# A change to a kernel

A Trainium2 kernel in Tile. Each change is traced through the code before it is run; then its result is given, and at the end why.

## The inputs

The reference program's inputs, by name, type and shape:

~~~text
x: float32 [4, 1024, 1024]
ctx_1024: float32 [4, 1024, 512]
L0_xattn_Wq: float32 [128, 512]
L0_xattn_bq: float32 [128]
L0_xattn_Wk: float32 [128, 512]
L0_xattn_bk: float32 [128]
L0_ffn_gate_w: float32 [8, 1024]
L0_ffn_w1: float32 [8, 704, 1024]
L0_ffn_w2: float32 [8, 1024, 704]
L0_ffn_w3: float32 [8, 704, 1024]
L0_ffn_sw1: float32 [704, 1024]
L0_ffn_sw2: float32 [1024, 704]
L0_ffn_sw3: float32 [704, 1024]
L0_ffn_expert_bias: float32 [8]
~~~

## The kernel

This version passes the check below. Parts that the changes do not touch are left out, as marked.

~~~python
import itertools
from contextlib import ExitStack
import concourse.bass as bass
import concourse.bass_types as bass_types
import concourse.tile as tile
from concourse import mybir
from concourse._compat import with_exitstack
F32 = mybir.dt.float32
BF16 = mybir.dt.bfloat16
I32 = mybir.dt.int32
AF = mybir.ActivationFunctionType
ALU = mybir.AluOpType
AX = mybir.AxisListType
PSUM = bass.MemoryType.PSUM
DRAM = bass.MemoryType.DRAM
P = 128
B, S, D = 4, 1024, 1024
C = 512
T = B * S
NT = T // P
HID = 704
E = 8
KC = D // P
CC = C // P
CH = CC // 2
NF = HID // P
TAIL = HID - NF * P
FC = NF + 1
W13 = 2 * HID
G = 2
SLOT = 512
NQ = SLOT // P
NS = 2 * T // SLOT + E - 1
NJ = T // SLOT
EPS = 1e-5
LEAST = 32
ROW = D + 32
EARLY = 5
_WIDTHS = dict(ident=P, tri=P, ones=P, before=E * E, upto=E * E, region=E, expert=E, full=NJ,
               slot=NS, part=1, token=NT, half=1)
_AT, CONSTS = {}, 0
for _k, _w in _WIDTHS.items():
    _AT[_k] = (CONSTS, CONSTS + _w)
    CONSTS += _w
def _bc(ap, axis, shape):
    return ap.unsqueeze(axis).to_broadcast(shape)
@with_exitstack
def xattn_moe_kernel(ctx: ExitStack, tc: tile.TileContext, x, ctxT, wqT, wkT, bqk, gwT, ebias,
                     w13, w2, w2t, sw13, sw2, sw2t, consts, out):
    nc = tc.nc
    dram = ctx.enter_context(tc.tile_pool(name="dram", bufs=1, space=DRAM))
    w13b = dram.tile([E * P, KC * W13], BF16, name="w13b")
    w2b = dram.tile([E * P, NF * D], BF16, name="w2b")
    w2tb = dram.tile([E * TAIL, D], BF16, name="w2tb")
    xrows = nc.dram_tensor("xrows", (E * T, ROW // 2), I32, kind="Internal").ap()
    x2d = [dram.tile([2 * P, D], F32, name=f"x2d_{i}") for i in range(NT // 2)]
    xtd = dram.tile([NT // 2, P, KC, 2 * P], F32, name="xtd")
    cp = ctx.enter_context(tc.tile_pool(name="cp", bufs=1))
    con = cp.tile([P, CONSTS], F32, name="con")
    def const(k):
        return con[:, _AT[k][0] : _AT[k][1]]
    ident = const("ident")
    trib, onesb = (cp.tile([P, P], BF16, name=f"{k}b") for k in ("tri", "ones"))
    before = const("before").rearrange("p (i j) -> p i j", j=E)
    count = cp.tile([P, NT + 1, E], F32, name="count")
    nc.vector.memset(count[:, 0, :], 0.0)
    li = cp.tile([P, NS, NQ], I32, name="li")
    wi = cp.tile([P, NS], I32, name="wi")
    wti = cp.tile([P, NS], I32, name="wti")
    width = cp.tile([P, NS, 1 + NQ], I32, name="width")
    beyond = cp.tile([P, NS, NQ], I32, name="beyond")
    tokens_of = [cp.tile([P, NQ], I32, name=f"toks_{i}") for i in range(NS)]
    listed = [dram.tile([P, D], BF16, name=f"listed_{i}") for i in range(NS * NQ)]
    xturned = [dram.tile([P, KC, SLOT], BF16, name=f"xturned_{i}") for i in range(NS)]
    places = bass_types.dram_disjoint_views(xrows, 2 * NT)
    transposes = ctx.enter_context(ExitStack())
    ps_t = transposes.enter_context(tc.tile_pool(name="ps_t", bufs=2, space=PSUM))
# ... lines 78 to 80 left out
    def pool(stack, name, bufs=1, side="left"):
        return stack.enter_context(
            tc.tile_pool(name=name, bufs=bufs, side=side, reuse_waits="tile"))
    def whole(ap):
        return ap
    def matmuls(pp, w, xT, blocks=KC, part=whole, start=True):
        for c in range(blocks):
            nc.tensor.matmul(part(pp), w(c), part(xT(c)), start=start and c == 0,
                             stop=c == blocks - 1, skip_group_check=not start)
        return pp
    def upwards(w, xT, hT, bank, hp, tail, n, part=whole, sp=None):
        def of(f):
            return matmuls(next(bank), lambda c: w[:, c, f * P : (f + 1) * P], xT, part=part)
# ... lines 94 to 97 left out
        for f in range(NF):
            pa, pb = of(f), of(NF + f)
            sg = (sp or hp).tile([P, SLOT], F32, tag="sg", name=f"sg_{n}_{f}", bufs=2)
# ... lines 101 to 104 left out
    def block(s):
        cur["xb"] = xb = cps[1].tile([P, 2, KC, 2 * P], F32, tag="xb", name=f"xb_{s}")
        nc.sync.dma_start(xb.rearrange("p u c k -> p u (c k)"),
                          xtd[2 * s : 2 * (s + 1)].rearrange("u p c k -> p u (c k)"))
    def of_two(ap):
        return ap.rearrange("p (u v t) -> p u v t", u=2, v=2)
    def two_tails(pt, hT, hp, n):
        pv, hv = of_two(pt), of_two(hT[:, NF, :])
        st = hp.tile([P, 2, P], F32, tag="st", name=f"st_{n}")
        sv = hp.tile([TAIL, 2, P], F32, tag="sv", name=f"sv_{n}")
        nc.scalar.activation(st[:TAIL], pv[:TAIL, :, 0, :], AF.Silu)
        nc.scalar.activation(st[TAIL:], pv[:TAIL, :, 1, :], AF.Silu)
        nc.scalar.copy(sv, pv[TAIL:, :, 0, :])
        nc.vector.tensor_tensor(hv[:TAIL, :, 0, :], st[:TAIL], sv, ALU.mult)
        nc.vector.tensor_tensor(hv[TAIL:, :, 1, :], st[TAIL:], pv[TAIL:, :, 1, :], ALU.mult)
    def differences(eng, one, a11, a12, a21, a22, low, rows):
        tt = eng.tensor_tensor
        if rows:
            tt(one[0], a21, a22, ALU.add)
            tt(one[1], one[0], a11, ALU.subtract)
            tt(one[2], a12, one[1], ALU.subtract)
            tt(low, a11, a21, ALU.subtract)
        else:
            tt(one[0], a12, a11, ALU.subtract)
            tt(one[1], a22, one[0], ALU.subtract)
            tt(one[2], a21, one[1], ALU.subtract)
            tt(low, a22, a12, ALU.subtract)
    def shared_up(s):
        xb = cur["xb"]
        cur["hT"] = hT = cps[1].tile([P, FC, SLOT], F32, tag="hT", name=f"hTc_{s}")
        return xb, hT
    def first_up(sp):
        xb, hT = shared_up(0)
        return upwards(sw13_sb, lambda c: xb[:, :, c, :], hT,
                       (bank(f"pu_{i}") for i in itertools.count()), cps[1], two_tails, "c0", sp=sp)
    def seven(a, b, pa, pb, pc_, blocks, between):
        a11, a12, a22, s1, s2, s4, s3 = a
        b11, b21, b22, t1, t2, t4, t3 = b
# ... lines 143 to 146 left out
        matmuls(pa, s2, t2, blocks, start=False)
# ... lines 148 to 150 left out
        matmuls(pa, s3, t3, blocks, start=False)
        between(4)
        matmuls(pc_, s4, b22, blocks, start=False)
        between(5)
        matmuls(pa, a22, t4, blocks, start=False)
# ... lines 156 to 159 left out
    HALF, KH, M = KC // 2, NF // 2, NF * P
    SQ = P // 4
    LT = S // P
    with ExitStack() as a:
# ... lines 164 to 172 left out
        def psum(name, bufs):
            return ps_a.enter_context(tc.tile_pool(name=name, bufs=bufs, space=PSUM))
        def pieces(experts):
            for e in experts:
                rows = slice(e * P, (e + 1) * P)
                for c in range(KC):
                    cols = slice(c * W13, (c + 1) * W13)
                    h, c = divmod(c, HALF)
                    src = w13[e * P + c * SQ : e * P + (c + 1) * SQ]
                    nc.gpsimd.dma_start(
                        w13b[rows, cols].rearrange("(j f) n -> j f n", j=4),
                        src.rearrange("f (j h n) -> j h f n", j=4, h=2)[:, h], max_dma_last_dim=8192)
                    yield
                for f in range(NF):
                    cols = slice(f * D, (f + 1) * D)
                    nc.gpsimd.dma_start(w2b[rows, cols], w2[rows, cols], max_dma_last_dim=8192)
                    yield
                tails = slice(e * TAIL, (e + 1) * TAIL)
                nc.gpsimd.dma_start(w2tb[tails, :], w2t[tails, :], max_dma_last_dim=8192)
                yield
        def convert(e):
            for _ in pieces((e,)):
                pass
        converting = pieces(range(EARLY))
        def transposed(dsts, src, n, second=None):
            for h, dst in enumerate(dsts):
                pt = ps_t.tile([P, HALF, P], F32, tag="pt", name=f"pt_{n}_{h}")
                for j in range(HALF):
                    c = h * HALF + j
                    nc.tensor.transpose(pt[:, j, :], src[:, c * P : (c + 1) * P], ident)
                if h and second:
                    nc.vector.tensor_copy(dst, pt)
                else:
                    nc.scalar.copy(dst, pt)
        def statistics(src, n):
            st = sm.tile([P, 2, 6], F32, tag="st", name=f"st_{n}")
            for h in range(2):
                nc.vector.bn_stats(st[:, h, :], src[:, h * 512 : (h + 1) * 512])
            mv = sm.tile([P, 2], F32, tag="mv", name=f"mv_{n}")
            nc.vector.bn_aggr(mv, st.rearrange("p h s -> p (h s)"))
            rn = sm.tile([P, 2], F32, tag="rn", name=f"rn_{n}", bufs=12)
            nc.gpsimd.tensor_scalar(rn[:, :1], mv[:, 1:], EPS, None, ALU.add)
            nc.gpsimd.tensor_tensor(rn[:, :1], rn[:, :1], const("half"), ALU.pow)
            nc.gpsimd.tensor_scalar(rn[:, 1:], mv[:, :1], rn[:, :1], -1.0, ALU.mult, ALU.mult)
            return rn
        qs, ks, aTs, ats, es = {}, {}, {}, {}, {}
        def queries(b):
            qs[b] = p1.tile([P, S], F32, tag="qT", name=f"qT_{b}")
            ks[b] = p1.tile([P, S], F32, tag="kT", name=f"kT_{b}")
            return half_queries(b)
        def to_turn(b):
            aTs[b] = (p3 if b % 2 else p1).tile([P, KC, S], F32, tag="aT", name=f"aT_{b}", bufs=1)
        contexts = {}
        def load_context(b, k, i):
            contexts[k, i] = p1.tile([P, CH, 256], F32, tag=f"ct{i}", name=f"ct_{b}_{k}_{i}", bufs=2)
            nc.sync.dma_start(contexts[k, i],
                              ctxT[b, :, i * CH : (i + 1) * CH, k * 256 : (k + 1) * 256])
        def ask_contexts(b, ks):
            for k, i in itertools.product(ks, range(2)):
                load_context(b, k, i)
        def half_queries(b):
            for h in range(2):
                pq = ps_e.tile([P, 2, 2, 256], F32, tag="pe", name=f"pq_{b}_{h}")
# ... lines 236 to 255 left out
        def energies(b, m):
            es[m] = pe = ps_e.tile([P, 2, 512], F32, tag="pe", name=f"pe_{b}_{m}")
            for h in range(2):
                nc.tensor.matmul(pe[:, h, :], qs[b][:, m * P : (m + 1) * P],
                                 ks[b][:, h * 512 : (h + 1) * 512], start=True, stop=True)
            nm = sm.tile([P, 1], F32, tag="nm", name=f"nm_{b}_{m}")
            nc.vector.tensor_reduce(nm, pe, AX.XY, ALU.max, negate=True)
            return nm
        def softmax(b, m, nm):
            at = p1.tile([P, S], F32, tag="at", name=f"at_{b}_{m}", bufs=2)
            su = sm.tile([P, 1], F32, tag="su", name=f"su_{b}_{m}")
            nc.scalar.activation(at, es.pop(m).rearrange("p h n -> p (h n)"), AF.Exp, bias=nm,
                                 accum_out=su)
            ats[b, m] = at, su
        def scaled(b, m, on_scalar):
            at, su = ats[b, m]
            rc = sm.tile([P, 1], F32, tag="rc", name=f"rc_{b}_{m}")
            nc.vector.reciprocal(rc, su)
            if on_scalar:
                nc.scalar.mul(at, at, rc)
            else:
                nc.vector.tensor_scalar_mul(at, at, rc)
        def turned(b, m, second=None):
            aT = aTs[b][:, :, m * P : (m + 1) * P]
            transposed([aT[:, :HALF], aT[:, HALF:]], ats.pop((b, m))[0], f"a{b}_{m}", second)
        def quarters(b):
            aT = aTs[b]
            return [aT[:, k * HALF : (k + 1) * HALF, h * 512 : (h + 1) * 512]
                    for k, h in ((0, 0), (0, 1), (1, 0), (1, 1))]
        t_sums = {}
        def first_sums(b, part):
            if b not in t_sums:
                t_sums[b] = [p4.tile([P, HALF, 512], F32, tag=f"t{i}", name=f"t{i}_{b}")
                             for i in range(2)]
            cols = slice(part * 256, (part + 1) * 256)
            b11, b12, _, b22 = (q[:, :, cols] for q in quarters(b))
            one, two = (t[:, :, cols] for t in t_sums[b])
            nc.vector.tensor_tensor(one, b12, b11, ALU.subtract)
            nc.vector.tensor_tensor(two, b22, one, ALU.subtract)
        def third_sum(b):
            _, two, four = t_sums[b]
            nc.vector.tensor_tensor(four, quarters(b)[2], two, ALU.subtract)
        def fourth_sum(b):
            b12, b22 = quarters(b)[1::2]
            nc.vector.tensor_tensor(b12, b22, b12, ALU.subtract)
        xin, xqs, xTs, x1s, norms = {}, {}, {}, {}, {}
        def load(g):
            x1 = p2.tile([P, D], F32, tag="x1", name=f"x1_{g}", bufs=7)
            nc.sync.dma_start(x1, x[g * P : (g + 1) * P, :])
            xin[g] = x1
        def load_quarters(g):
            xqs[g] = xq = p4.tile([P, 4, D // 4], F32, tag="xq", name=f"xq_{g}", bufs=2)
            quarters_of(xq, x[g * P : (g + 1) * P, :])
        def quarters_of(dst, src):
            src = src.rearrange("(i a) (j f) -> j a i f", a=SQ, j=4)
            for j in range(4):
                nc.sync.dma_start(dst[j * SQ : (j + 1) * SQ], src[j])
        def tokens(g):
            xTs[g] = [p3.tile([P, HALF, P], F32, tag=f"x{g % 2}{h}", name=f"xT_{g}_{h}",
                              bufs=1 + g % 2 * h)
                      for h in range(2)]
            src = xqs.pop(g).rearrange("p i (h c f) -> p h i c f", h=2, f=SQ)
            for h, dst in enumerate(xTs[g]):
                nc.vector.transpose(dst.rearrange("p c (i a) -> p i c a", a=SQ), src[:, h])
        def first_norm(g):
            x1 = xin.pop(g)
            rn = norms.pop(g)
            nc.scalar.activation(x1, x1, AF.Identity, bias=rn[:, 1:])
            x1s[g] = x1, rn[:, :1]
        def row_sums(g):
            (a11, a12), (a21, a22) = xTs[g], xTs[g + 1]
            one = [p3.tile([P, HALF, P], F32, tag=f"s{i}", name=f"s{i}_{g}", bufs=1)
                   for i in range(3)]
            differences(nc.gpsimd, one, a11, a12, a21, a22, a21, True)
            return a11, a12, a22, *one, a21
        def product(g, b, a, between):
            b11, b12, b21, b22 = quarters(b)
            one, two, four = t_sums[b]
            pa, pb, pc_ = (ps_m.tile([P, 512], F32, tag=k, name=f"{k}_{g}") for k in ("pa", "pb", "pc"))
            adds = ((0, 0, pa), (1, 1, pc_), (0, 1, pa), (0, 0, pb), (1, 1, pa), (0, 1, pc_),
                    (1, 0, pa))
            def then(k):
                v, h, py = adds[k]
                x1, rs = x1s[g + v]
                cols = slice(h * 512, (h + 1) * 512)
                nc.vector.scalar_tensor_tensor(x1[:, cols], py, rs, x1[:, cols], ALU.mult, ALU.add)
                if k == 5:
                    stored(g)
                if k == 6:
                    stored(g + 1)
                between(k)
            seven([lambda c, w=w: w[:, c, :] for w in a],
                  [lambda c, w=w: w[:, c, :] for w in (b11, b21, b22, one, two, four, b12)],
                  pa, pb, pc_, HALF, then)
        def stored(g):
            x1 = x1s[g][0]
            nc.sync.dma_start(x2d[g // 2][g % 2 * P : (g % 2 + 1) * P, :], x1)
            norms[g] = statistics(x1, f"2_{g}")
        ys, ms, xtTs, spreads = {}, {}, {}, {}
        def back(g):
            ys[g] = y = p2.tile([P, 4, D // 4], F32, tag="y", name=f"y_{g}")
            quarters_of(y, x2d[g // 2][g % 2 * P : (g % 2 + 1) * P, :])
        def masked(g):
            ms[g] = m = sm.tile([P, 2, 2, 4], F32, tag="m", name=f"m_{g}", bufs=2)
            for v in range(2):
                nc.vector.tensor_tensor(m[:, v], _bc(quarter, 1, [P, 2, 4]),
                                        _bc(norms[g + v], 2, [P, 2, 4]), ALU.mult)
        def spread(g):
            pt = ps_t.tile([P, 16], F32, tag="pt", name=f"sp_{g}")
            nc.tensor.matmul(pt, fold, ms.pop(g).rearrange("p v r i -> p (v r i)"), start=True,
                             stop=True)
            spreads[g] = sp = sm.tile([P, 2, 2, 4], F32, tag="sp", name=f"sp_{g}", bufs=2)
            nc.vector.tensor_copy(sp.rearrange("p v r i -> p (v r i)"), pt)
        def normed(g):
            v = g % 2
            sp, y = spreads[g - v], ys[g]
            for i in range(4):
                nc.scalar.activation(y[:, i], y[:, i], AF.Identity, bias=sp[:, v, 1, i : i + 1],
                                     scale=sp[:, v, 0, i : i + 1])
        def turn(g):
            v = g % 2
            if v == 0:
                xtTs[g] = p2.tile([P, KC, 2 * P], F32, tag="xtT", name=f"xtT_{g}", bufs=1)
            xtT = xtTs[g - v]
            nc.vector.transpose(
                xtT[:, :, v * P : (v + 1) * P].rearrange("p c (i a) -> p i c a", a=SQ),
                ys.pop(g).rearrange("p i (c f) -> p i c f", f=SQ))
            if v:
                nc.sync.dma_start(xtd[g // 2], xtT)
        def gate_parts(g):
            xtT = xtTs.pop(g)
            gp = ps_t.tile([P, 2 * P], F32, tag="pt", name=f"gp_{g}")
            for r in range(2):
                for j in range(4):
                    nc.tensor.matmul(gp[32 * j : 32 * (j + 1), :], gw_sb[:, 2 * j + r, :],
                                     xtT[:, 2 * j + r, :], start=r == 0, stop=r == 1)
            gs = p2.tile([P, 2 * P], F32, tag="gs", name=f"gs_{g}", bufs=1)
            nc.scalar.copy(gs, gp)
            return gs
        def gate(lg, gs):
            for i in range(G):
                nc.tensor.matmul(lg[:, i, :], gs[:, i * P : (i + 1) * P], sel, start=True, stop=True)
        def exponents(g, lg):
            ex = sm.tile([P, G, E], F32, tag="ex", name=f"ex_{g}")
            nc.scalar.activation(ex, lg, AF.Exp, scale=-1.0)
            return ex
        def route(g, ex):
            full, one = [P, G, E, E], [P, E, E]
            nc.vector.tensor_scalar_add(ex, ex, 1.0)
            sc = sm.tile([P, G, E], F32, tag="sc", name=f"sc_{g}")
            nc.vector.reciprocal(sc, ex)
            sb = sm.tile([P, G, E], F32, tag="sb", name=f"sb_{g}")
            nc.vector.tensor_tensor(sb, sc, _bc(eb_sb, 1, [P, G, E]), ALU.add)
            gt = sm.tile(full, F32, tag="gt", name=f"gt_{g}", bufs=2)
            eq = sm.tile(full, F32, tag="eq", name=f"eq_{g}", bufs=2)
# ... lines 411 to 416 left out
            place = sm.tile([P, G, E], F32, tag="place", name=f"place_{g}")
            nc.vector.tensor_reduce(place, gt, AX.X, ALU.add)
            mask = sm.tile([P, G, E], BF16, tag="mask", name=f"mask_{g}")
            nc.vector.tensor_single_scalar(mask, place, 2.0, ALU.is_lt)
            ss = sm.tile([P, 2, G], F32, tag="ss", name=f"ss_{g}")
            ohs = []
            for k in range(2):
                oh = sm.tile([P, G, E], F32, tag="oh", name=f"oh_{g}_{k}", bufs=4)
                nc.vector.tensor_single_scalar(oh, place, float(k), ALU.is_equal)
                ps = sm.tile([P, G, E], F32, tag="prs", name=f"prs_{g}_{k}")
# ... lines 427 to 430 left out
        def counts(pc_, mask):
            for i, w in enumerate((trib, onesb)):
                nc.tensor.matmul(pc_[:, i].rearrange("p g e -> p (g e)"), w,
                                 mask.rearrange("p g e -> p (g e)"), start=True, stop=True)
        def lists_of(g, pc_, ohs):
# ... lines 436 to 439 left out
            rank = sm.tile([P, G, E], F32, tag="rank", name=f"rank_{g}")
            nc.vector.tensor_tensor(rank, count[:, tiles, :], pc_[:, 0], ALU.add)
            at = sm.tile([P, G, E], F32, tag="rat", name=f"rat_{g}")
            nc.vector.tensor_tensor(at, rank, _bc(const("region"), 1, [P, G, E]), ALU.add)
            tois = []
            for k in range(2):
                pr = sm.tile([P, G, E], F32, tag="pr", name=f"pr_{g}_{k}")
                nc.vector.tensor_tensor(pr, ohs[k], at, ALU.mult)
                to = sm.tile([P, G], F32, tag="to", name=f"to_{g}_{k}")
                nc.vector.tensor_reduce(to, pr, AX.X, ALU.add)
                toi = sm.tile([P, G], I32, tag="toi", name=f"toi_{g}_{k}", bufs=4)
# ... lines 451 to 453 left out
        def weights_of(g, ss):
            made = []
            for i in range(G):
                w = sm.tile([P, 2, 2], F32, tag="w", name=f"w_{g}_{i}", bufs=4)
                nc.vector.tensor_tensor(w, _bc(norms.pop(g + i), 2, [P, 2, 2]),
                                        _bc(ss[:, :, i], 1, [P, 2, 2]), ALU.mult)
                rr = p2.tile([P, 2, ROW], BF16, tag="rr", name=f"rr_{g}_{i}")
                nc.gpsimd.tensor_copy(
                    rr[:, :, D:].bitcast(I32),
                    _bc(const("token")[:, g + i : g + i + 1], 1, [P, 2, (ROW - D) // 2]))
                made.append((w, rr))
            return made
        def weighted(g, w, rr):
            x2 = x1s.pop(g)[0]
            for k in range(2):
                nc.scalar.activation(rr[:, k, :D], x2, AF.Identity, bias=w[:, 1, k : k + 1],
                                     scale=w[:, 0, k : k + 1])
        def scatter(g, tois, rrs):
            for i in range(G):
                for k in range(2):
                    nc.gpsimd.indirect_dma_start(
                        out=places[2 * (g + i) + k],
                        out_offset=bass.IndirectOffsetOnAxis(ap=tois[k][:, i : i + 1], axis=0),
                        in_=rrs[i][1][:, k, :].bitcast(I32), in_offset=None)
        def features(dst, src, blocks):
            n = len(blocks)
            for j in range(4):
                h, c = divmod(blocks[0], HALF)
                nc.sync.dma_start(
                    dst(slice(j * SQ, (j + 1) * SQ), slice(blocks[0], blocks[0] + n)),
                    src[c * SQ : (c + n) * SQ, 2 * j + h, :].rearrange("(c f) n -> f c n", f=SQ))
        wq_sb, wk_sb = ([wp.tile([P, CH, P], F32, name=f"{n}{i}_sb") for i in range(2)]
# ... lines 486 to 491 left out
        bqk_sb = wp.tile([P, 2], F32, name="bqk_sb")
# ... lines 493 to 498 left out
        with tc.manual_schedule(engines=vector_scalar | {mybir.EngineType.SP}):
            ps_e = psum("ps_e", 3)
            for dst, k in ((trib, "tri"), (onesb, "ones")):
                nc.vector.tensor_copy(dst, const(k))
            halves = queries(0)
            next(halves)
# ... lines 505 to 508 left out
            gw_sb = wp.tile([P, KC, 32], F32, name="gw_sb")
# ... lines 510 to 512 left out
            fold = wp.tile([P, P], F32, name="fold")
# ... lines 514 to 518 left out
            quarter = wp.tile([P, 4], F32, name="quarter")
            nc.vector.tensor_reduce(quarter, ident.rearrange("p (j r) -> p j r", j=4), AX.X, ALU.add)
            eb_sb = wp.tile([P, E], F32, name="eb_sb")
# ... lines 522 to 556 left out
            for p in range(NT // 2):
# ... lines 558 to 560 left out
                if g == NT - LT:
                    attention.close()
                    cps.append(pool(shared, "c0"))
                    sw13_sb = cps[0].tile([P, KC, W13], F32, name="sw13_sb")
                def weights_block(c):
                    features(lambda j, c: sw13_sb[j, c], sw13, range(c, c + 1))
                nms = {}
                last = i + 2 == LT and b + 2 < B
                def looked(m):
                    if ahead:
                        nms[m] = energies(b + 1, m)
                def softened(m):
                    if ahead:
                        softmax(b + 1, m, nms[m])
# ... lines 575 to 579 left out
                if i == 0:
                    t_sums[b].append(p3.tile([P, HALF, 512], F32, tag="t4", name=f"t4_{b}", bufs=1))
                def between(k):
                    if 0 < k < NQ + 2:
                        next(converting, None)
                    if k == 0:
# ... lines 586 to 592 left out
                        if p:
                            masked(g - 2)
                        if g + 2 < NT:
                            load(g + 2)
                            load_quarters(g + 2)
                            load_quarters(g + 3)
                    elif k == 1:
                        if p:
                            spread(g - 2)
# ... lines 602 to 610 left out
                    elif k == 2:
                        looked(i + 1)
                        if p > 1:
                            mask, ss, ohs = routing.pop(g - 4)
                            pc_ = ps_s.tile([P, 2, G, E], F32, tag="lg", name=f"pc_{g}")
                            counts(pc_, mask)
                            listing[g - 4] = pc_, ohs
                        softened(i + 1)
                        if p:
                            normed(g - 2)
                        if g + 2 < NT:
                            if i + 4 == LT and b + 2 < B:
                                ask_contexts(b + 2, (0, 1))
                            norms[g + 2] = statistics(xin[g + 2], f"1_{g + 2}")
                        if g + 2 == NT:
                            two_sums.close()
                            cps.append(pool(shared, "c3"))
# ... lines 628 to 671 left out
                    elif k == 6:
                        if p:
                            lg = ps_s.tile([P, G, E], F32, tag="lg", name=f"lg_{g}")
# ... lines 675 to 687 left out
            pc = ctx.enter_context(tc.tile_pool(name="pc", bufs=6, space=PSUM))
            def bank(n):
                return pc.tile([P, 512], F32, tag="pc", name=n)
            c2 = pool(shared, "c2")
            sw2_sb = c2.tile([P, NF, D], F32, name="sw2_sb")
            nc.sync.dma_start(sw2_sb, sw2)
            sw2t_sb = c2.tile([P, D], F32, name="sw2t_sb")
            for k in range(2):
                nc.sync.dma_start(sw2t_sb[k * TAIL : (k + 1) * TAIL], sw2t)
            vs = [c2.tile([P, KH, 512], F32, name=f"vs{i}") for i in range(3)]
            cw = pool(sums, "cw")
            ws = [cw.tile([P, HALF, M], F32, name=f"ws{i}") for i in range(2)]
# ... lines 700 to 704 left out
            def to_lists(g, name, mask, ohs, rrs):
                pc_ = bank(name)[:, : 2 * G * E].rearrange("p (i g e) -> p i g e", i=2, g=G)
                counts(pc_, mask)
                tois = lists_of(g, pc_, ohs)
                for v in range(G):
                    weighted(g + v, *rrs[v])
                scatter(g, tois, rrs)
# ... lines 712 to 731 left out
            for _ in ups:
                pass
    def gather(dst, src, idx, **bound):
        nc.gpsimd.indirect_dma_start(out=dst, out_offset=None, in_=src,
                                     in_offset=bass.IndirectOffsetOnAxis(ap=idx, axis=0), **bound)
    bps = []
    def tables(tb):
        n = count[:, NT, :]
        def summed(dst, shape, in0, in1, op, name):
            pr = tb.tile([P, NT * E], F32, tag="s", name=f"s_{name}")
            a, b = shape[1:]
            pr = pr[:, : a * b].rearrange("p (a b) -> p a b", b=b)
            nc.vector.tensor_tensor(pr, in0, in1, op)
            nc.vector.tensor_reduce(dst, pr, AX.X, ALU.add)
        def small(name, shape=(P, E)):
            return tb.tile(list(shape), F32, name=name)
        tt, ts = nc.vector.tensor_tensor, nc.vector.tensor_scalar
        steps = small("steps", (P, NT))
        ts(steps, const("token"), const("part"), None, ALU.subtract)
        blocks, nsl = small("blocks"), small("nsl")
        summed(blocks, [P, E, NT], _bc(n, 2, [P, E, NT]), _bc(steps, 1, [P, E, NT]), ALU.is_gt,
               "blocks")
        summed(nsl, [P, E, NJ], _bc(n, 2, [P, E, NJ]), _bc(const("full"), 1, [P, E, NJ]), ALU.is_gt,
               "nsl")
        yield
        load_, most, prior = small("load"), small("most", (P, 1)), small("prior")
        pairs_, left = small("pairs", (P, E, E)), small("left", (P, 1))
        for _ in range(E - 1):
            nc.vector.tensor_scalar_max(load_, nsl, 1.0)
            nc.vector.reciprocal(load_, load_)
            tt(load_, load_, blocks, ALU.mult)
            nc.vector.tensor_reduce(most, load_, AX.X, ALU.max)
            ts(load_, load_, most, None, ALU.is_ge)
# ... lines 765 to 787 left out
        sl = tb.tile([P, NS], F32, name="sl")
        nc.vector.tensor_scalar_min(sl, const("slot"), last)
        sh = [P, NS, E]
        es = tb.tile([P, NS], F32, name="es")
        summed(es, sh, _bc(sl, 2, sh), _bc(ends, 1, sh), ALU.is_ge, "es")
        oh = tb.tile(sh, F32, name="ohs")
        nc.vector.tensor_tensor(oh, _bc(es, 2, sh), _bc(const("expert"), 1, sh), ALU.is_equal)
        first = tb.tile([P, NS], F32, name="first")
        summed(first, sh, oh, _bc(starts, 1, sh), ALU.mult, "first")
        nth = tb.tile([P, NS], F32, name="nth")
        nc.vector.tensor_tensor(nth, sl, first, ALU.subtract)
        yield
        cap, at = small("cap", (P, NS)), small("at", (P, NS))
        summed(cap, sh, oh, _bc(each, 1, sh), ALU.mult, "cap")
        nc.vector.tensor_scalar_mul(cap, cap, float(P))
        tt(at, nth, cap, ALU.mult)
        place0 = small("place0", (P, NS))
        nc.vector.scalar_tensor_tensor(place0, es, float(T), at, ALU.mult, ALU.add)
        sq = [P, NS, NQ]
        places0 = small("places0", sq)
        tt(places0, _bc(place0, 2, sq), _bc(const("token")[:, :NQ], 1, sq), ALU.add)
        yield
        held = small("held", (P, NS - 2))
        tt(held, es[:, 2:], es[:, :-2], ALU.is_equal)
        twice = tb.tile([P, 1], F32, name="twice")
        nc.vector.tensor_scalar(twice, const("part"), float(TAIL), -float(TAIL), ALU.is_ge, ALU.mult)
        nc.vector.tensor_tensor(twice, twice, const("part"), ALU.add)
        for dst, many, row in ((wi, P, const("part")), (wti, TAIL, twice)):
            wf = tb.tile([P, NS], F32, name=f"wf{many}")
# ... lines 817 to 821 left out
        rows_n = tb.tile([P, NS], F32, name="rows_n")
        summed(rows_n, sh, oh, _bc(n, 1, sh), ALU.mult, "rows_n")
        tt(rows_n, rows_n, at, ALU.subtract)
        tt(rows_n, rows_n, cap, ALU.min)
        real = tb.tile([P, NS], F32, name="real")
        nc.vector.tensor_tensor(real, const("slot"), sl, ALU.is_equal)
        nc.vector.tensor_tensor(rows_n, rows_n, real, ALU.mult)
        wide = tb.tile([P, NS, 1 + NQ], F32, name="wide")
        nc.vector.tensor_scalar(wide[:, :, 0], rows_n, float(LEAST), float(SLOT), ALU.max, ALU.min)
        for q in range(NQ):
            nc.vector.tensor_scalar(wide[:, :, 1 + q], rows_n, float(q * P), 512.0 - LEAST,
                                    ALU.is_gt, ALU.mult)
        nc.vector.tensor_scalar_add(wide[:, :, 1:], wide[:, :, 1:], float(LEAST))
        nc.vector.tensor_copy(width, wide)
        over = tb.tile([P, NS, NQ], F32, name="over")
        sh = [P, NS, NQ]
        nc.vector.tensor_tensor(over, _bc(const("token")[:, :NQ], 1, sh), _bc(rows_n, 2, sh),
                                ALU.is_ge)
        base, off = small("base", (P, 1)), small("off", sq)
        nc.vector.tensor_scalar_mul(base, es[:, :1], float(T))
        nc.vector.scalar_tensor_tensor(off, places0, base, over, ALU.subtract, ALU.mult)
        tt(places0, places0, off, ALU.subtract)
        nc.vector.tensor_copy(li, places0)
        nc.vector.tensor_scalar_mul(over, over, float(T))
        nc.vector.tensor_copy(beyond, over)
    weights, slots = [], {}
    def fetch_up(s):
        bp = bps[s % 2]
        if s < 2:
            weights.append((bp.tile([P, KC, W13], BF16, name=f"w13_{s}"),
                            bp.tile([P, NF, D], BF16, name=f"w2_{s}"),
                            bp.tile([P, D], BF16, name=f"w2t_{s}")))
        gather(weights[s % 2][0].rearrange("p c n -> p (c n)"), w13b, wi[:, s : s + 1],
               bounds_check=E * P - 1, oob_is_err=False)
    def fetch_down(s):
        gather(weights[s % 2][1].rearrange("p f d -> p (f d)"), w2b, wi[:, s : s + 1],
               bounds_check=E * P - 1, oob_is_err=False)
        gather(weights[s % 2][2], w2tb, wti[:, s : s + 1], bounds_check=E * TAIL - 1,
               oob_is_err=False)
    def fetch_turned(s):
        slots[s] = bt.tile([P, KC, SLOT], BF16, tag="xT", name=f"xTb_{s}")
        nc.sync.dma_start(slots[s], xturned[s])
    def widths(s):
        pe = nc.tensor
        for k in range(1 + NQ):
            many = pe.value_load(width[:1, s, k : k + 1], min_val=LEAST, max_val=SLOT)
            shape = pe.shape_register(k + (1 + NQ) * (s % 2))
            pe.move_shape([shape], [[(1, many)]])
            yield lambda ap, shape=shape: ap.shape_from_register(shape)
    with shared, tc.manual_schedule(engines=vector_scalar | {mybir.EngineType.SP}):
        c1 = pool(ctx, "c1", 1, "right")
        sx = pool(sums, "sx", 1, "right")
        ws.append(sx.tile([P, HALF, M], F32, name="ws2"))
        def up(s):
# ... lines 876 to 878 left out
            for f in range(NF):
# ... lines 880 to 886 left out
                one, two, five = (c1.tile([P, 256], F32, tag=k, name=f"{k}_{s}_{f}", bufs=n)
# ... lines 888 to 914 left out
        def hidden_sums(s):
            hv = cur["hT"][:, : 2 * KH, :].rearrange("p k (u v t) -> p k u v t", u=2, v=2)
            hs = [c1.tile([P, KH, 2, P], F32, tag=f"hs{i}", name=f"hs{i}_{s}") for i in range(4)]
            for u in range(2):
                differences(nc.vector, [h[:, :, u] for h in hs[:3]], hv[:, :KH, u, 0],
                            hv[:, KH:, u, 0], hv[:, :KH, u, 1], hv[:, KH:, u, 1], hs[3][:, :, u],
                            True)
            cur["hs"] = hs
        x2s = {}
        def rows_of(s, u):
            return slice((2 * s + u) * 2 * P, (2 * s + u + 1) * 2 * P)
        def residuals(s):
            for u in range(2):
                x2s[u] = c1.tile([P, 2, D], F32, tag="x2", name=f"x2c_{s}_{u}", bufs=2)
                nc.sync.dma_start(x2s[u], x2d[2 * s + u].rearrange("(v p) d -> p v d", v=2))
        def turns():
            blocks = list(itertools.product(range(NS), range(NQ)))
            gathered, quartered, half = {}, {}, {}
            def ask(n):
                s, q = blocks[n]
                gathered[n] = xg = tr.tile([P, ROW], BF16, tag="xg", name=f"xgt_{n}", bufs=3)
                gather(xg.bitcast(I32), xrows, li[:, s, q : q + 1])
            def listed_out(n):
                s, q = blocks[n]
                xg = gathered.pop(n)
                nc.sync.dma_start(listed[n], xg[:, :D])
                nc.vector.tensor_tensor(tokens_of[s][:, q : q + 1], xg[:, D : D + 2].bitcast(I32),
                                        beyond[:, s, q : q + 1], ALU.bitwise_or)
            def quarters_in(n):
                quartered[n] = xq = tr.tile([P, 4, D // 4], BF16, tag="xq", name=f"xqt_{n}", bufs=3)
                quarters_of(xq, listed[n])
            def turn_block(n):
                s, q = blocks[n]
                h, v = divmod(q, 2)
                if v == 0:
                    half[s, h] = tr.tile([P, KC, 2 * P], BF16, tag="xh", name=f"xh_{n}", bufs=1)
                xh = half[s, h]
                nc.vector.transpose(
                    xh[:, :, v * P : (v + 1) * P].rearrange("p c (i a) -> p i c a", a=SQ),
                    quartered.pop(n).rearrange("p i (c f) -> p i c f", f=SQ))
                if v:
                    nc.sync.dma_start(xturned[s][:, :, h * 2 * P : (h + 1) * 2 * P],
                                      half.pop((s, h)))
            steps = turn_block, quarters_in, listed_out, ask
            for t in range(len(blocks) + 6):
                for step, behind in zip(steps, (6, 4, 2, 0)):
                    if 0 <= t - behind < len(blocks):
                        step(t - behind)
                yield
        def down_pair(s, u, more=None):
            hT, hs = cur["hT"], cur["hs"]
            x2 = x2s.pop(u)
            r = rows_of(s, u)
            t0, t1 = (slice((2 * u + v) * P, (2 * u + v + 1) * P) for v in range(2))
            h0, h1 = slice(0, 512), slice(512, 1024)
            a = [lambda c, k=k, t=t: hT[:, k * KH + c, t] for k, t in ((0, t0), (1, t0), (1, t1))]
            a += [lambda c, h=h: h[:, c, u, :] for h in hs]
            b = [lambda c, v=v: v[:, c] for v in (v11, v21, v22, *vs, v12)]
            pa, pb, pc_, pd = (bank(f"q{k}_{s}_{u}") for k in "abcd")
            def rest(py, t, h, start=False):
                nc.tensor.matmul(py, hT[:, NF - 1, t], sw2_sb[:, NF - 1, h], start=start, stop=True,
                                 skip_group_check=not start)
            def tails(*both):
                for k, (py, t, h) in enumerate(both):
                    k = slice(k * TAIL, (k + 1) * TAIL)
                    nc.tensor.matmul(py, hT[k, NF, t], sw2t_sb[k, h], start=False, stop=True,
                                     skip_group_check=True)
            def add(v, h, py):
                nc.vector.tensor_tensor(x2[:, v, h], x2[:, v, h], py, ALU.add)
            def between(k):
                if k == 0:
                    add(0, h0, pa)
                elif k == 1:
                    add(1, h1, pc_)
                    rest(pd, t1, h1, True)
                elif k == 2:
                    add(0, h1, pa)
                elif k == 3:
                    rest(pb, t0, h0)
                elif k == 4:
                    add(1, h1, pa)
                elif k == 5:
                    rest(pc_, t0, h1)
                    tails((pb, t0, h0), (pd, t1, h1))
                    add(0, h0, pb)
                    add(1, h1, pd)
                else:
                    rest(pa, t1, h0)
                    tails((pc_, t0, h1), (pa, t1, h0))
                    add(0, h1, pc_)
                    add(1, h0, pa)
                if s > 1 and k == 3:
                    next(turning, None)
                if more:
                    more(k)
            seven(a, b, pa, pb, pc_, KH, between)
            nc.sync.dma_start(out[r, :].rearrange("(v p) d -> p v d", v=2), x2)
        def kept_bank():
            banks.append(bank(f"bank{len(banks)}"))
            nc.vector.memset(banks[-1], 0.0)
        def last_steps(k):
            if k == NQ:
                for _ in range(2):
                    kept_bank()
        banks = []
        tb = ExitStack()
# ... lines 1021 to 1023 left out
        for s in range(NJ):
# ... lines 1025 to 1050 left out
            if s + 1 < NJ:
                xb = cur["xb"]
                cur["xs"] = xs = [sx.tile([P, HALF, 2 * P], F32, tag=f"xs{i}", name=f"xs{i}_{s}")
# ... lines 1054 to 1068 left out
    def slot_tails(pt, hT, hp, n):
        st = hp.tile([P, SLOT], F32, tag="st", name=f"st_{n}")
        sv = hp.tile([TAIL, SLOT], F32, tag="sv", name=f"sv_{n}")
        nc.scalar.activation(st[:TAIL], pt[:TAIL], AF.Silu)
        nc.scalar.activation(st[TAIL:, P : 2 * P], pt[:TAIL, P : 2 * P], AF.Silu)
        nc.scalar.copy(sv, pt[TAIL:])
        nc.vector.tensor_tensor(hT[:TAIL, NF, :], st[:TAIL], sv, ALU.mult)
        nc.vector.tensor_tensor(hT[TAIL:, NF, P : 2 * P], st[TAIL:, P : 2 * P],
                                pt[TAIL:, P : 2 * P], ALU.mult)
    def down_tails(pys, hT, wt):
        for h in range(2):
            for q in range(2):
                k = slice(q * TAIL, (q + 1) * TAIL)
                nc.tensor.matmul(pys[q][h], hT[k, NF, q * P : (q + 1) * P],
                                 wt[k, h * 512 : (h + 1) * 512], start=True, stop=True)
    def down(py, h, hT, q, w, wt, part):
        toks, cols = slice(q * P, (q + 1) * P), slice(h * 512, (h + 1) * 512)
        if q > 1:
            nc.tensor.matmul(part(py), hT[:, NF, toks], part(wt[:, cols]), start=True, stop=False)
        for f in range(NF):
            nc.tensor.matmul(part(py), hT[:, f, toks], part(w[:, f, cols]), start=False,
                             stop=f == NF - 1, skip_group_check=q < 2)
    hiddens = [bx.tile([P, FC, SLOT], BF16, name=f"hTb_{i}", bufs=1) for i in range(2)]
# ... lines 1092 to 1096 left out
    for s in range(NS):
        parts = nextparts
        w13_s, w2_s, w2t_s = weights[s % 2]
        xT, toks = slots.pop(s), tokens_of[s]
# ... lines 1101 to 1109 left out
        yt = bx.tile([P, NQ, D], F32, tag="yt", name=f"yt_{s}")
# ... lines 1111 to 1125 left out
        if s:
            for one, other in itertools.product(adds[s], adds[s - 1]):
                tc.add_manual_dep(one, other.name, mybir.DependencyInfo(
# ... lines 1129 to 1133 left out
    def put(k, v):
        c[:, _AT[k][0] : _AT[k][1]] = v
# ... lines 1136 to 1151 left out
    def up(w1, w3):
        a, b = np.swapaxes(w1, -1, -2), np.swapaxes(w3, -1, -2)
        m = NF * P
        w = np.concatenate([a[..., :m], b[..., :m], a[..., m:], b[..., m:]], -1)
        return np.swapaxes(w.reshape(*w.shape[:-2], KC, P, W13), -3, -2)
    def down(w2):
        w = np.swapaxes(w2, -1, -2)
        head = w[..., : NF * P, :]
        return np.swapaxes(head.reshape(*w.shape[:-2], NF, P, D), -3, -2), w[..., NF * P :, :]
    def split(w):
        return w.T.reshape(w.shape[1] // P, P, w.shape[0]).transpose(1, 0, 2)
# ... lines 1163 to 1181 left out
def kernel(**inputs):
# ... lines 1183 to 1189 left out
    for name, a in _inputs(_np, inputs).items():
        arrays[f"in_{name}_dram"] = a
        args.append(nc.dram_tensor(f"in_{name}_dram", a.shape, _mybir.dt.from_np(a.dtype),
                                   kind="ExternalInput").ap())
    args.append(nc.dram_tensor("out_0_dram", (T, D), F32, kind="ExternalOutput").ap())
# ... lines 1195 to 1199 left out
~~~

## The check

Each version is built for the chip and then run in the instruction-level simulator with its race detector on. The run must end, and the outputs must be finite and agree with the reference within bounds. A version can fail by a data race, a semaphore race, a deadlock, NaN or inf, wrong values, a read of memory that it has not written, or a refusal by the build. The simulator fills memory that was never written with NaN and refuses most reads of bytes that still belong to an earlier tile. Tile gives a tile its slot at its first write; tiles of one tag take their slots in the order in which the code first writes them, while other ready work may be reordered; a deadlock over slots is found when the kernel is built.

## Change 1, to the kernel above

~~~diff
--- before.py
+++ after.py
@@ -35,6 +35,7 @@
 EPS = 1e-5
 LEAST = 32
 ROW = D + 32
+REGION = T + SLOT
 EARLY = 5
 _WIDTHS = dict(ident=P, tri=P, ones=P, before=E * E, upto=E * E, region=E, expert=E, full=NJ,
                slot=NS, part=1, token=NT, half=1)
@@ -52,11 +53,12 @@
     w13b = dram.tile([E * P, KC * W13], BF16, name="w13b")
     w2b = dram.tile([E * P, NF * D], BF16, name="w2b")
     w2tb = dram.tile([E * TAIL, D], BF16, name="w2tb")
-    xrows = nc.dram_tensor("xrows", (E * T, ROW // 2), I32, kind="Internal").ap()
+    xrows = nc.dram_tensor("xrows", (E * REGION, ROW // 2), I32, kind="Internal").ap()
     x2d = [dram.tile([2 * P, D], F32, name=f"x2d_{i}") for i in range(NT // 2)]
     xtd = dram.tile([NT // 2, P, KC, 2 * P], F32, name="xtd")
     cp = ctx.enter_context(tc.tile_pool(name="cp", bufs=1))
     con = cp.tile([P, CONSTS], F32, name="con")
+    region = cp.tile([P, E], F32, name="region")
     def const(k):
         return con[:, _AT[k][0] : _AT[k][1]]
     ident = const("ident")
@@ -64,15 +66,14 @@
     before = const("before").rearrange("p (i j) -> p i j", j=E)
     count = cp.tile([P, NT + 1, E], F32, name="count")
     nc.vector.memset(count[:, 0, :], 0.0)
-    li = cp.tile([P, NS, NQ], I32, name="li")
+    firsts = cp.tile([P, NS], I32, name="firsts")
     wi = cp.tile([P, NS], I32, name="wi")
     wti = cp.tile([P, NS], I32, name="wti")
     width = cp.tile([P, NS, 1 + NQ], I32, name="width")
     beyond = cp.tile([P, NS, NQ], I32, name="beyond")
     tokens_of = [cp.tile([P, NQ], I32, name=f"toks_{i}") for i in range(NS)]
-    listed = [dram.tile([P, D], BF16, name=f"listed_{i}") for i in range(NS * NQ)]
     xturned = [dram.tile([P, KC, SLOT], BF16, name=f"xturned_{i}") for i in range(NS)]
-    places = bass_types.dram_disjoint_views(xrows, 2 * NT)
+    places = bass_types.dram_disjoint_views(xrows, 2 * NT + E * NQ)
     transposes = ctx.enter_context(ExitStack())
     ps_t = transposes.enter_context(tc.tile_pool(name="ps_t", bufs=2, space=PSUM))
     shared = ctx.enter_context(ExitStack())
@@ -177,11 +178,7 @@
                 rows = slice(e * P, (e + 1) * P)
                 for c in range(KC):
                     cols = slice(c * W13, (c + 1) * W13)
-                    h, c = divmod(c, HALF)
-                    src = w13[e * P + c * SQ : e * P + (c + 1) * SQ]
-                    nc.gpsimd.dma_start(
-                        w13b[rows, cols].rearrange("(j f) n -> j f n", j=4),
-                        src.rearrange("f (j h n) -> j h f n", j=4, h=2)[:, h], max_dma_last_dim=8192)
+                    nc.gpsimd.dma_start(w13b[rows, cols], w13[rows, cols], max_dma_last_dim=8192)
                     yield
                 for f in range(NF):
                     cols = slice(f * D, (f + 1) * D)
@@ -440,7 +437,7 @@
             rank = sm.tile([P, G, E], F32, tag="rank", name=f"rank_{g}")
             nc.vector.tensor_tensor(rank, count[:, tiles, :], pc_[:, 0], ALU.add)
             at = sm.tile([P, G, E], F32, tag="rat", name=f"rat_{g}")
-            nc.vector.tensor_tensor(at, rank, _bc(const("region"), 1, [P, G, E]), ALU.add)
+            nc.vector.tensor_tensor(at, rank, _bc(region, 1, [P, G, E]), ALU.add)
             tois = []
             for k in range(2):
                 pr = sm.tile([P, G, E], F32, tag="pr", name=f"pr_{g}_{k}")
@@ -466,8 +463,9 @@
         def weighted(g, w, rr):
             x2 = x1s.pop(g)[0]
             for k in range(2):
-                nc.scalar.activation(rr[:, k, :D], x2, AF.Identity, bias=w[:, 1, k : k + 1],
-                                     scale=w[:, 0, k : k + 1])
+                nc.scalar.activation(rr[:, k, :D].rearrange("p (j c f) -> p j c f", j=4, f=SQ),
+                                     x2.rearrange("p (c j f) -> p j c f", j=4, f=SQ), AF.Identity,
+                                     bias=w[:, 1, k : k + 1], scale=w[:, 0, k : k + 1])
         def scatter(g, tois, rrs):
             for i in range(G):
                 for k in range(2):
@@ -500,6 +498,7 @@
             ps_e = psum("ps_e", 3)
             for dst, k in ((trib, "tri"), (onesb, "ones")):
                 nc.vector.tensor_copy(dst, const(k))
+            nc.vector.tensor_scalar_mul(region, const("region"), REGION / T)
             halves = queries(0)
             next(halves)
             next(halves)
@@ -597,8 +596,6 @@
                             load_quarters(g + 2)
                             load_quarters(g + 3)
                     elif k == 1:
-                        if p:
-                            spread(g - 2)
                         if ahead:
                             scaled(b + 1, i, on_scalar=True)
                         if i == 0:
@@ -617,6 +614,7 @@
                             listing[g - 4] = pc_, ohs
                         softened(i + 1)
                         if p:
+                            spread(g - 2)
                             normed(g - 2)
                         if g + 2 < NT:
                             if i + 4 == LT and b + 2 < B:
@@ -753,6 +751,17 @@
                "blocks")
         summed(nsl, [P, E, NJ], _bc(n, 2, [P, E, NJ]), _bc(const("full"), 1, [P, E, NJ]), ALU.is_gt,
                "nsl")
+        behind, zeros = small("behind", (P, E, NQ)), tb.tile([P, ROW // 2], I32, name="zeros")
+        nc.vector.memset(zeros, 0)
+        tt(behind, _bc(n, 2, [P, E, NQ]), _bc(const("token")[:, :NQ], 1, [P, E, NQ]), ALU.add)
+        tt(behind, behind, _bc(region, 2, [P, E, NQ]), ALU.add)
+        bi = tb.tile([P, E, NQ], I32, name="bi")
+        nc.vector.tensor_copy(bi, behind)
+        for e, q in itertools.product(range(E), range(NQ)):
+            nc.gpsimd.indirect_dma_start(
+                out=places[2 * NT + e * NQ + q],
+                out_offset=bass.IndirectOffsetOnAxis(ap=bi[:, e, q : q + 1], axis=0), in_=zeros,
+                in_offset=None)
         yield
         load_, most, prior = small("load"), small("most", (P, 1)), small("prior")
         pairs_, left = small("pairs", (P, E, E)), small("left", (P, 1))
@@ -801,11 +810,6 @@
         summed(cap, sh, oh, _bc(each, 1, sh), ALU.mult, "cap")
         nc.vector.tensor_scalar_mul(cap, cap, float(P))
         tt(at, nth, cap, ALU.mult)
-        place0 = small("place0", (P, NS))
-        nc.vector.scalar_tensor_tensor(place0, es, float(T), at, ALU.mult, ALU.add)
-        sq = [P, NS, NQ]
-        places0 = small("places0", sq)
-        tt(places0, _bc(place0, 2, sq), _bc(const("token")[:, :NQ], 1, sq), ALU.add)
         yield
         held = small("held", (P, NS - 2))
         tt(held, es[:, 2:], es[:, :-2], ALU.is_equal)
@@ -822,6 +826,11 @@
         rows_n = tb.tile([P, NS], F32, name="rows_n")
         summed(rows_n, sh, oh, _bc(n, 1, sh), ALU.mult, "rows_n")
         tt(rows_n, rows_n, at, ALU.subtract)
+        place0, some = small("place0", (P, NS)), small("some", (P, NS))
+        nc.vector.tensor_single_scalar(some, rows_n, 0.0, ALU.is_gt)
+        tt(some, some, at, ALU.mult)
+        nc.vector.scalar_tensor_tensor(place0, es, float(REGION), some, ALU.mult, ALU.add)
+        nc.vector.tensor_copy(firsts, place0)
         tt(rows_n, rows_n, cap, ALU.min)
         real = tb.tile([P, NS], F32, name="real")
         nc.vector.tensor_tensor(real, const("slot"), sl, ALU.is_equal)
@@ -837,11 +846,6 @@
         sh = [P, NS, NQ]
         nc.vector.tensor_tensor(over, _bc(const("token")[:, :NQ], 1, sh), _bc(rows_n, 2, sh),
                                 ALU.is_ge)
-        base, off = small("base", (P, 1)), small("off", sq)
-        nc.vector.tensor_scalar_mul(base, es[:, :1], float(T))
-        nc.vector.scalar_tensor_tensor(off, places0, base, over, ALU.subtract, ALU.mult)
-        tt(places0, places0, off, ALU.subtract)
-        nc.vector.tensor_copy(li, places0)
         nc.vector.tensor_scalar_mul(over, over, float(T))
         nc.vector.tensor_copy(beyond, over)
     weights, slots = [], {}
@@ -928,24 +932,27 @@
                 x2s[u] = c1.tile([P, 2, D], F32, tag="x2", name=f"x2c_{s}_{u}", bufs=2)
                 nc.sync.dma_start(x2s[u], x2d[2 * s + u].rearrange("(v p) d -> p v d", v=2))
         def turns():
-            blocks = list(itertools.product(range(NS), range(NQ)))
-            gathered, quartered, half = {}, {}, {}
-            def ask(n):
-                s, q = blocks[n]
-                gathered[n] = xg = tr.tile([P, ROW], BF16, tag="xg", name=f"xgt_{n}", bufs=3)
-                gather(xg.bitcast(I32), xrows, li[:, s, q : q + 1])
-            def listed_out(n):
-                s, q = blocks[n]
-                xg = gathered.pop(n)
-                nc.sync.dma_start(listed[n], xg[:, :D])
-                nc.vector.tensor_tensor(tokens_of[s][:, q : q + 1], xg[:, D : D + 2].bitcast(I32),
-                                        beyond[:, s, q : q + 1], ALU.bitwise_or)
+            quartered, half, rows = {}, {}, {}
+            def first_of(s):
+                first = nc.sync.value_load(firsts[:1, s : s + 1], min_val=0,
+                                           max_val=E * REGION - SLOT)
+                rows[s] = xrows[bass.ds(first, SLOT)]
+                tk = tr.tile([P, NQ], I32, tag="tk", name=f"tk_{s}", bufs=2)
+                nc.sync.dma_start(tk, rows[s][:, D // 2].rearrange("(q p) -> p q", p=P))
+                return tk
             def quarters_in(n):
-                quartered[n] = xq = tr.tile([P, 4, D // 4], BF16, tag="xq", name=f"xqt_{n}", bufs=3)
-                quarters_of(xq, listed[n])
+                s, q = divmod(n, NQ)
+                if q == 0:
+                    rows[s] = first_of(s), rows[s]
+                quartered[n] = xq = tr.tile([P, 4, D // 4], BF16, tag="xq", name=f"xqt_{n}", bufs=5)
+                quarters_of(xq, rows[s][1][q * P : (q + 1) * P].bitcast(BF16)[:, :D])
             def turn_block(n):
-                s, q = blocks[n]
+                s, q = divmod(n, NQ)
                 h, v = divmod(q, 2)
+                if q == 0:
+                    toks, tk = tokens_of[s], rows.pop(s)[0]
+                    nc.vector.tensor_single_scalar(tk, tk, T - 1, ALU.bitwise_and)
+                    nc.vector.tensor_tensor(toks, tk, beyond[:, s], ALU.bitwise_or)
                 if v == 0:
                     half[s, h] = tr.tile([P, KC, 2 * P], BF16, tag="xh", name=f"xh_{n}", bufs=1)
                 xh = half[s, h]
@@ -955,10 +962,10 @@
                 if v:
                     nc.sync.dma_start(xturned[s][:, :, h * 2 * P : (h + 1) * 2 * P],
                                       half.pop((s, h)))
-            steps = turn_block, quarters_in, listed_out, ask
-            for t in range(len(blocks) + 6):
-                for step, behind in zip(steps, (6, 4, 2, 0)):
-                    if 0 <= t - behind < len(blocks):
+            steps = turn_block, quarters_in
+            for t in range(NS * NQ + 4):
+                for step, behind in zip(steps, (4, 0)):
+                    if 0 <= t - behind < NS * NQ:
                         step(t - behind)
                 yield
         def down_pair(s, u, more=None):
~~~

### Trace

1. Hunks in order.
- `REGION = T + SLOT` = 4608.
- `xrows` grows to `E * REGION` = 36864 rows of 528 int32; new SBUF tile `region` [128, 8].
- `li` becomes `firsts` [128, 23]; `listed` goes; `places` grows from 64 to 96 views.
- `pieces`: `w13b` is now a plain casting copy of `w13`.
- `lists_of` adds `region` instead of `const("region")`.
- `weighted` permutes the columns written to `rr`.
- `region` is written once on VectorE.
- `spread(g - 2)` moves from `k == 1` to `k == 2` (PSUM tag `pt`, tag `sp`).
- `tables`: 32 indirect scatters of `zeros` through `places[64..95]`.
- The old `place0`, with `places0` and `li`, is removed; `firsts` is formed from `es`, `at`, `rows_n`.
- `turns`: the gather, `listed` and tag `xg` go; a `value_load` on the sync queue, a dynamic slice of `xrows`, tag `tk` (bufs 2), `xq` bufs 5, lag 4.

2. Are the region bases right? The old `place0 = es * T + at` implies `const("region")` = e·4096; `_constants` is left out. The factor 4608/4096 = 1.125 is exact, giving e·4608, at most 32256. The write precedes the first `lists_of` in code, and `con` is already read by the neighbouring `tensor_copy(dst, const(k))`. This closes.

3. Does the feature order match? `weighted` writes position j·256 + c·32 + f from feature c·128 + j·32 + f. `quarters_of` puts token i·32 + a, columns j·256 onward, at partition j·32 + a, slot i. The 32×32 transpose then places `xh[j·32 + f, c, i·32 + a]` = position j·256 + c·32 + f = feature c·128 + j·32 + f. Partition p of block c holds feature c·128 + p. The host `up` lays `w13` out as row e·128 + p, block c = feature c·128 + p, which the plain copy keeps. For c = 1, j = 2, f = 5: position 549, feature 197, partition 69 of block 1, and 128 + 69 = 197. The orders agree. Each activation operand has three free dims with a contiguous run of 32, in SBUF. The bf16 cast in `pieces` stays on the GpSimd queue, where the Trainium skill (DMA: Bandwidth & Descriptors) places casting DMAs.

4. Does the moved `spread` lose its order? `masked(g - 2)` writes `ms` at k = 0, `spread` pops it at k = 2 and stands directly before `normed(g - 2)`, which reads `spreads[g - 2]`. The rest of `between` is left out, so other users of `spreads` and of tag `pt` at k = 1 and 2 cannot be checked. The `pt` tile is written by one matmul and released by the copy on the next line, so it holds no slot across later work.

5. Are all rows read also written? `const("token")[p, q]` is q·128 + p, since `steps = token - part` serves as block starts. So `bi` = e·4608 + n_e + q·128 + p covers rows n_e to n_e + 511 of each region; n_e ≤ 4096 gives at most 4607, inside the region. Indices are unique within each DMA and disjoint from the scattered rows 0 to n_e − 1. A slot starts at `at` if `at` < n_e, else at 0, and reads 512 rows, so its last row is at most n_e + 510. With n_e = 1000 and `at` = 768, rows 768 to 1279 are read, and 1000 to 1511 are zeroed. With n_e = 0, rows 0 to 511 are zeros. The bound 36864 − 512 = 36352 admits every start, at most 32256 + 4095 = 36351. Coverage is complete if the writes land first; `zeros` is set by its `memset` and `bi` by its `tensor_copy` before the scatters.

6. Token numbers. Column `D // 2` = 512 of `xrows` is the first int32 of `rr[:, :, D:]`, the token number. Rows past `rows_n` get `beyond` = 4096 ORed in, as before; zero rows give 4096, rows of the next slot give 4096 + token. The `bitwise_and` with 4095 leaves tokens below 4096 unchanged. Values hold.

7. Slots in `turns`. At t = 0, `quarters_in(0)` takes `tk_0` and `xq_0`. At t = 4, `turn_block(0)` runs first and frees `xq_0` and finishes with `tk_0`, then `quarters_in(4)` takes `tk_1`. At most four or five `xq` are live against bufs 5, two `tk` against bufs 2. The last trip, t = 95, turns block 91 of 92. `rows[s] = first_of(s), rows[s]` evaluates the call first, so the second element is the slice; `rows.pop(s)` at t = 4s + 4 follows the last use at t = 4s + 3. The generator has 96 steps against 98 before; its drivers are partly left out. No slot cycle appears.

8. Is the read of `xrows` ordered after its writes? All writes go through `dram_disjoint_views`, and the reads use `xrows` itself, in the old gather too. The old reads were issued on the GpSimd queue with a static pattern over the whole tensor; the new ones are issued on the sync queue through `bass.ds(first, SLOT)`. The Trainium skill (DMA: Bandwidth & Descriptors) states that a shared queue does not order two DMAs and only the completion semaphore does. The old gather therefore passed the race detector through a tracked dependency on the views or through a barrier, not through queue order. The chain `firsts` ← `tables` ← `count` does not include the scatters' completion. The zero scatters are views of the same call and precede `firsts` in code. How Tile treats a dynamic slice of the parent tensor, the Trainium skill does not say. A race is possible here and is not shown.

9. Is the `tk` load legal? The line is `nc.sync.dma_start(tk, rows[s][:, D // 2].rearrange("(q p) -> p q", p=P))`. The source has shape [128, 4], with step 528 int32 along p and 128·528 = 67584 int32 along q. The last dim is not contiguous: each 4-byte element is its own run. The Trainium skill (DMA: Bandwidth & Descriptors) warns that a strided last dim lowers to one descriptor per element and says to make the last dim contiguous. That is 512 descriptors, 32 per engine, far under the 65,535 limit, so no hang follows. Every other printed DMA has a contiguous last dim of at least 256 elements or a whole row; this call is the only element-wise one, and it carries no keyword that admits such a pattern. It also combines that pattern with a register offset, as does `bitcast(BF16)` in `quarters_in`. This is the operand most exposed to a builder check.

10. Registers and space. `value_load` runs 23 times on the sync engine, each value used by 17 DMAs over four steps, inside a manual schedule. SBUF in `tr` loses three `xg` of 2112 bytes and gains two `xq` of 2048; `zeros` adds 2112 bytes to `tb`. Growth is small.

11. Weighing. Layout, coverage, bounds and slot counts close in steps 2 to 7. Two exposures remain. The element-wise, register-offset DMA of step 9 is met at build time, at the first `first_of(0)`, on every schedule, ahead of anything in the run. The ordering of the sync-queue reads after the scatters in step 8 is only possible and comes later. The forecast is a refusal by the build at the `tk` load, with a DRAM race second and a pass third.

Verdict before the run: the build refuses it (chance of passing: 27 in 100).

### Result

The version passed the check. It also gave the right result on a Trainium2 chip.

## Why change 1 passed

A near version read memory that it had not written, or went out of bounds:

~~~text
RuntimeError: Attempt to read data for DRAM tensor xrows accessed memory that's partially uninitialized
~~~

From that version to this one (the hunks that bear on the fault; 3 others are left out):

~~~diff
--- before.py
+++ after.py
@@ -36,4 +36,5 @@
 LEAST = 32
 ROW = D + 32
+REGION = T + SLOT
 EARLY = 5
 _WIDTHS = dict(ident=P, tri=P, ones=P, before=E * E, upto=E * E, region=E, expert=E, full=NJ,
@@ -53,9 +54,10 @@
     w2b = dram.tile([E * P, NF * D], BF16, name="w2b")
     w2tb = dram.tile([E * TAIL, D], BF16, name="w2tb")
-    xrows = nc.dram_tensor("xrows", (E * T, ROW // 2), I32, kind="Internal").ap()
+    xrows = nc.dram_tensor("xrows", (E * REGION, ROW // 2), I32, kind="Internal").ap()
     x2d = [dram.tile([2 * P, D], F32, name=f"x2d_{i}") for i in range(NT // 2)]
     xtd = dram.tile([NT // 2, P, KC, 2 * P], F32, name="xtd")
     cp = ctx.enter_context(tc.tile_pool(name="cp", bufs=1))
     con = cp.tile([P, CONSTS], F32, name="con")
+    region = cp.tile([P, E], F32, name="region")
     def const(k):
         return con[:, _AT[k][0] : _AT[k][1]]
@@ -72,5 +74,5 @@
     tokens_of = [cp.tile([P, NQ], I32, name=f"toks_{i}") for i in range(NS)]
     xturned = [dram.tile([P, KC, SLOT], BF16, name=f"xturned_{i}") for i in range(NS)]
-    places = bass_types.dram_disjoint_views(xrows, 2 * NT)
+    places = bass_types.dram_disjoint_views(xrows, 2 * NT + E * NQ)
     transposes = ctx.enter_context(ExitStack())
     ps_t = transposes.enter_context(tc.tile_pool(name="ps_t", bufs=2, space=PSUM))
@@ -749,4 +752,15 @@
         summed(nsl, [P, E, NJ], _bc(n, 2, [P, E, NJ]), _bc(const("full"), 1, [P, E, NJ]), ALU.is_gt,
                "nsl")
+        behind, zeros = small("behind", (P, E, NQ)), tb.tile([P, ROW // 2], I32, name="zeros")
+        nc.vector.memset(zeros, 0)
+        tt(behind, _bc(n, 2, [P, E, NQ]), _bc(const("token")[:, :NQ], 1, [P, E, NQ]), ALU.add)
+        tt(behind, behind, _bc(region, 2, [P, E, NQ]), ALU.add)
+        bi = tb.tile([P, E, NQ], I32, name="bi")
+        nc.vector.tensor_copy(bi, behind)
+        for e, q in itertools.product(range(E), range(NQ)):
+            nc.gpsimd.indirect_dma_start(
+                out=places[2 * NT + e * NQ + q],
+                out_offset=bass.IndirectOffsetOnAxis(ap=bi[:, e, q : q + 1], axis=0), in_=zeros,
+                in_offset=None)
         yield
         load_, most, prior = small("load"), small("most", (P, 1)), small("prior")
@@ -797,8 +811,4 @@
         nc.vector.tensor_scalar_mul(cap, cap, float(P))
         tt(at, nth, cap, ALU.mult)
-        place0 = small("place0", (P, NS))
-        nc.vector.scalar_tensor_tensor(place0, es, float(T), at, ALU.mult, ALU.add)
-        nc.vector.tensor_scalar_min(place0, place0, float(E * T - SLOT))
-        nc.vector.tensor_copy(firsts, place0)
         yield
         held = small("held", (P, NS - 2))
@@ -817,4 +827,9 @@
         summed(rows_n, sh, oh, _bc(n, 1, sh), ALU.mult, "rows_n")
         tt(rows_n, rows_n, at, ALU.subtract)
+        place0, some = small("place0", (P, NS)), small("some", (P, NS))
+        nc.vector.tensor_single_scalar(some, rows_n, 0.0, ALU.is_gt)
+        tt(some, some, at, ALU.mult)
+        nc.vector.scalar_tensor_tensor(place0, es, float(REGION), some, ALU.mult, ALU.add)
+        nc.vector.tensor_copy(firsts, place0)
         tt(rows_n, rows_n, cap, ALU.min)
         real = tb.tile([P, NS], F32, name="real")
~~~

The exposed place is `rows[s] = xrows[bass.ds(first, SLOT)]` in `first_of`. It reads 512 rows in a run, however few the expert holds. The old gather avoided this: `li` sent every index marked by `over` back to `base`. The deciding rule comes from the code and the message: every row of the slice must have been written.

Three pieces keep it. The 32 scatters of `zeros` through `places[2 * NT + e * NQ + q]` fill rows n to n + 511 of each region, n being the expert's count. `REGION = T + SLOT` makes room for them: n ≤ 4096 ends at row 4607 of 4608. `tt(some, some, at, ALU.mult)` starts a slot at `at` only where `at` < n, else at row 0, so no read passes row n + 511.

The near version had `place0` = `es`·`T` + `at`, clamped only to `E * T - SLOT`, and no zero fill. `scatter` writes 8192 of its 32768 rows, so a partly filled slot ran into unwritten rows: "xrows accessed memory that's partially uninitialized". The message names no instruction; the `tk` load or `quarters_of` is the likely reader. The zero fill without `some`, or the reverse: not run.

The trace in hindsight. Steps 9 and 11 went wrong. Step 9 said the `tk` load "carries no keyword that admits such a pattern" and is "most exposed to a builder check"; step 11 forecast "a refusal by the build at the `tk` load". A builder check was assumed with no printed line or rule behind it. The page that step 9 cites says a strided last dim lowers to one descriptor per element, which is advice on cost. Its hard limit is 65,535 descriptors per engine, and step 9 had itself counted 32. The passing version built and ran with that load as printed. The near version also built and ran, but the hunks left out of its diff leave open whether its load is the same.

Step 5 reached the real risk and closed it; its numbers, and those of steps 3, 7 and 10, recount correctly, with one slip: the bound "at most n_e + 510" fails for an expert with no rows, where a slot would end at row 511, which is n + 511 and still zeroed. The race of step 8 was not reported for the passing version, and what orders those reads is not printed.

To carry over. When an indexed gather is replaced by a fixed-length slice at a runtime offset, check that every row from the start to start + length − 1 has a writer, for partly filled and empty slots too. A strided last dim in a DMA should be counted against the descriptor limit; as the `tk` load shows, it is not by itself proof of a refusal.
